# A change to a kernel

A Trainium2 kernel in raw Bass. Each change is traced through the code before it is run; then its result is given, and at the end why.

## The inputs

From the reference program:

~~~python
kernel_name = 'mk_recurrent_d1_jaxref_r8_f6554f'
_drawn_inputs = setup_inputs
def setup_inputs(seed: int=0):
    np.random.seed(seed)
    _w = jnp.asarray
    def _L0_attn_setup():
        import jax, jax.numpy as jnp
        import numpy as np
        B, L, D = (2, 256, 256)
        H, G, E = (16, 4, 128)
        KV = H // G
        OUT = D
        key = jax.random.key(seed)
        ks = jax.random.split(key, 12)
        s_in = 1.0 / np.sqrt(D)
        s_o = 1.0 / np.sqrt(H * E)
        return {'x': jax.random.normal(ks[0], (B, L, D), jnp.float32), 'Wq': jax.random.normal(ks[1], (D, H * E), jnp.float32) * s_in, 'bq': jnp.zeros((H * E,), jnp.float32), 'Wk': jax.random.normal(ks[2], (D, KV * E), jnp.float32) * s_in, 'bk': jnp.zeros((KV * E,), jnp.float32), 'Wv': jax.random.normal(ks[3], (D, KV * E), jnp.float32) * s_in, 'bv': jnp.zeros((KV * E,), jnp.float32), 'Wo': jax.random.normal(ks[4], (H * E, OUT), jnp.float32) * s_o, 'bo': jnp.zeros((OUT,), jnp.float32), 'gamma': jnp.ones((OUT,), jnp.float32), 'beta': jnp.zeros((OUT,), jnp.float32)}
    _L0_attn_in = _L0_attn_setup()
    def _L0_ffn_setup():
        import jax, jax.numpy as jnp
        import numpy as np
        HIDDEN = 256
        INTER = 1024
        BATCH, LOCAL_SEQ = (2, 512)
        key = jax.random.key(seed)
        k1, k2, k3 = jax.random.split(key, 3)
        h_shard = jax.random.normal(k1, (BATCH, LOCAL_SEQ, HIDDEN), dtype=jnp.float32)
        w_gate_up = jax.random.normal(k2, (2 * INTER, HIDDEN), dtype=jnp.float32) * 0.02
        w_down = jax.random.normal(k3, (HIDDEN, INTER), dtype=jnp.float32) * 0.02
        return {'h_shard': h_shard, 'w_gate_up': w_gate_up, 'w_down': w_down}
    _L0_ffn_in = _L0_ffn_setup()
    _d = {'L0_attn_x': _L0_attn_in['x'], 'L0_attn_Wq': _L0_attn_in['Wq'], 'L0_attn_bq': _L0_attn_in['bq'], 'L0_attn_Wk': _L0_attn_in['Wk'], 'L0_attn_bk': _L0_attn_in['bk'], 'L0_attn_Wv': _L0_attn_in['Wv'], 'L0_attn_bv': _L0_attn_in['bv'], 'L0_attn_Wo': _L0_attn_in['Wo'], 'L0_attn_bo': _L0_attn_in['bo'], 'L0_attn_gamma': _L0_attn_in['gamma'], 'L0_attn_beta': _L0_attn_in['beta'], 'L0_ffn_w_gate_up': _L0_ffn_in['w_gate_up'], 'L0_ffn_w_down': _L0_ffn_in['w_down']}
    _x0 = _d['L0_attn_x']
    _d['L0_attn_x'] = jax.random.normal(jax.random.fold_in(jax.random.key(seed), 1), (4, 512, 256), dtype=_x0.dtype)
    del _x0
    return _d
def setup_inputs(seed=0):
    import zlib
    import numpy as np
    out = dict(_drawn_inputs(seed))
    spreads = {'L0_attn_bq': (0.0, 0.8),
     'L0_attn_bk': (0.0, 0.8),
     'L0_attn_bv': (0.0, 0.8),
     'L0_attn_bo': (0.0, 0.8),
     'L0_attn_gamma': (1.0, 0.6),
     'L0_attn_beta': (0.0, 0.8)}
    factors = {'L0_attn_Wq': 8.0,
     'L0_attn_Wk': 8.0,
     'L0_attn_Wv': 8.0,
     'L0_attn_Wo': 8.0,
     'L0_ffn_w_gate_up': 2.798}
    for name, (base, spread) in spreads.items():
        noise = np.random.default_rng([zlib.crc32(name.encode()), seed]).standard_normal(out[name].shape)
        drawn = base * np.exp(spread * noise) if base else spread * noise
        out[name] = jnp.asarray(drawn.astype(out[name].dtype))
    for name, factor in factors.items():
        out[name] = (out[name] * factor).astype(out[name].dtype)
    return out
~~~

## The kernel

This version passes the check below. Parts that the changes do not touch are left out, as marked.

~~~python
import math
from contextlib import ExitStack
import numpy as np
import concourse.bass as bass
from concourse import mybir
F32 = mybir.dt.float32
F32R = mybir.dt.float32r
ALU = mybir.AluOpType
ACT = mybir.ActivationFunctionType
P = 128
B, L, D = 4, 512, 256
H, KV, E = 16, 4, 128
G = H // KV
F = 1024
DC = D // P
FC = F // P
T = L // P
EPS = 1e-5
SCALE = 1.0 / math.sqrt(E)
MASK = -1e9 / SCALE
BIG = 3.0e38
# ... lines 22 to 27 stand in the diff
SEGMENT = """
s1.0 t3.0 o s1.1 t3.1 s1.2 p3.0 t3.2 s1.3 s0.0 p3.1 t3.3 s0.1 p3.2 s0.2
t2.0 s0.3 p3.3 V t2.1 K p2.0 o t2.2 Q0 W Q1 Q2 p2.1
t1.0 p2.2 t1.1 S3.0 Q3 p1.0 S3.1 o p1.1
t0.0 S3.2 S3.3 o S2.0 S2.1 S2.2 p0.0 S2.3
"""
LAST_SEGMENT = """
s1.0 t3.0 o t3.1 s1.1 p3.0 t3.2 s1.2 s1.3 p3.1 s0.0 s0.1 t3.3 p3.2 s0.2 s0.3
t2.0 p3.3 t2.1 t2.2 p2.0
t1.0 p2.1 o p2.2 t1.1
t0.0 p1.0 o p1.1 o p0.0
"""
ROW_END_ACT = (("gelu", "s0.0"),)
ROW_END_DVE = (("statistics", "t2.1"), ("norm", "t2.2"))
ROW_END_POOL = (("residual", "s1.3"), ("root", "s0.0"), ("out0", "s0.3"), ("out1", "s0.3"), ("out2", "s0.3"),
# ... lines 43 to 61 left out
def segment(kv, last=False, text=None):
    pending = kv * T - 1
    for word in (text or (LAST_SEGMENT if last else SEGMENT)).split():
        kind, rest = word[0].lower(), word[1:]
        of = kv + 1 if word[0] in "KVWQS" else kv
        if kind == "q":
            yield kind, of, int(rest)
        elif kind in "kvw":
            yield kind, of
        elif kind == "o":
# ... lines 72 to 74 left out
        else:
            t, i = map(int, rest.split("."))
# ... lines 77 to 95 left out
def proj_index(step):
    return step[1] * PROJ_OF_KV + PROJ.index(step[0].upper() + "".join(map(str, step[2:])))
def highs_done(step):
    return step[1] * (PROJ_OF_KV - 1) + sum(w != "V" for w in PROJ[:proj_index(step) % PROJ_OF_KV + 1])
def ring(last=False):
# ... lines 101 to 108 left out
def pair_index(u, j):
    return kv_of(u) * PAIRS_OF_KV + sum(tile + 1 for tile in range(tile_of(u) + 1, T)) + j
# ... lines 111 to 130 left out
        before = steps[i - 1] if i else ("start",)
        if before[0] in ("k", "w", "q", "t") or before[0] == "p" and before[2] == tile_of(before[1]):
# ... lines 133 to 137 left out
def build(nc, x, wq, wk, wv, wo, wgu, wd, bqkv, rows, ident_in, mask_in, g_scratch, out):
    ctx = ExitStack()
    def sb(name, shape, dt=F32, stack=ctx):
        return stack.enter_context(nc.sbuf_tensor(name, shape, dt))
    def pb(name, shape, stack=ctx):
        return stack.enter_context(nc.psum_tensor(name, shape, F32))
    def sem(name):
        return ctx.enter_context(nc.semaphore(name))
    def pair(name, shape, stack=ctx):
        return [sb(f"{name}_{part}", shape, F32R, stack) for part in ("hi", "lo")]
    def f32(ap):
        return ap.bitcast(F32)
    x_v = x.rearrange("b (t p) d -> b p t d", p=P)
    out_v = out.rearrange("b (t p) d -> b p t d", p=P)
    g_v = g_scratch.rearrange("b (t p) d -> b p t d", p=P)
    wq_s = pair("wq", [P, DC, H * E])
    wk_s = pair("wk", [P, DC, KV * E])
    wv_s = pair("wv", [P, DC, KV * E])
    wo_s = pair("wo", [P, H, D])
    xnT = pair("xnT", [P, DC, B * L])
    norm = sb("norm", [P, B * T, 2])
    bias = sb("bias", [P, H + 2 * KV])
    rowc = sb("rowc", [P, 3, D])
    ident = sb("ident", [P, P])
    mask = sb("mask", [P, L])
    neghalf = sb("neghalf", [P, T])
    warm = sb("warm", [P, 1])
    bo_row, gamma_row, beta_row = (rowc[:, i, :] for i in range(3))
    early = ExitStack()
# ... lines 167 to 177 stand in the diff
    hid = sb("hid", [P, 2, L], F32, early)
    g_out = sb("g_out", [P, T, D], F32, early)
    early.close()
    qT = [pair(f"qT{g}", [P, L]) for g in range(G)]
    kT = pair("kT", [P, L])
    q_first = sb("q_first", [P, G, P])
    k_first = sb("k_first", [P, P])
    vT = sb("vT", [P, L])
    v_s = [pair(f"v{i}", [P, T, E]) for i in range(2)]
    probs = [sb(f"probs{t}", [P, G, (t + 1) * P]) for t in range(T)]
    pT = [pair(f"pT{i}", [P, G * P]) for i in range(2)]
    cT = pair("cT", [P, G * P])
    y = sb("y", [P, T, D])
    least = sb("least", [P, UNITS, G])
    total = sb("total", [P, UNITS, G])
    inv = sb("inv", [P, UNITS, G])
    x_b = sb("x_b", [P, T, D])
    g_b = sb("g_b", [P, T, D])
    xn_b = sb("xn_b", [P, T, D])
    res = sb("res", [P, T, D])
    stats3 = sb("stats3", [P, T, 6])
    mv3 = sb("mv3", [P, T, 2])
    ve3 = sb("ve3", [P, T])
    rstd3 = sb("rstd3", [P, T])
# ... lines 202 to 209 stand in the diff
    ctx_ps = down_ps[:, 2, :]
    y_ps = down_ps[:, 3, 0:D]
# ... lines 212 to 218 stand in the diff
    ffn_hi, ffn_split_dve, ffn_split_pool = sem("ffn_hi"), sem("ffn_split_dve"), sem("ffn_split_pool")
    attn_hi, attn_split = sem("attn_hi"), sem("attn_split")
    stats_done, aggr_done, var_made, rstd_made = (
        sem("stats_done"), sem("aggr_done"), sem("var_made"), sem("rstd_made"))
    xn_made, xT_done, xT_hi, xT_split = sem("xn_made"), sem("xT_done"), sem("xT_hi"), sem("xT_split")
    gate_done, up_done, gate_silu, hid_made, hid_hi, hid_split = (
        sem("gate_done"), sem("up_done"), sem("gate_silu"), sem("hid_made"), sem("hid_hi"), sem("hid_split"))
    down_done, g_made, g_stored = sem("down_done"), sem("g_made"), sem("g_stored")
    g_free = sem("g_free")
    proj_done, proj_hi, proj_split = sem("proj_done"), sem("proj_hi"), sem("proj_split")
    scores_done, masked, exp_done, inv_made, probs_made = (
        sem("scores_done"), sem("masked"), sem("exp_done"), sem("inv_made"), sem("probs_made"))
    probsT_done, probsT_hi, probsT_split = sem("probsT_done"), sem("probsT_hi"), sem("probsT_split")
    ctx_done, ctx_hi, ctx_split = sem("ctx_done"), sem("ctx_hi"), sem("ctx_split")
    y_done, y_added = sem("y_done"), sem("y_added")
    x_b_in, g_b_in, xn_b_made, gelu_done, res_made = (
        sem("x_b_in"), sem("g_b_in"), sem("xn_b_made"), sem("gelu_done"), sem("res_made"))
    stats3_done, aggr3_done, var3_made, rstd3_made, z_made, out_made, out_stored, pool_chain = (
        sem("stats3_done"), sem("aggr3_done"), sem("var3_made"), sem("rstd3_made"), sem("z_made"),
        sem("out_made"), sem("out_stored"), sem("pool_chain"))
    table_warm = sem("table_warm")
    tile_gelu, tile_var, tile_root, tile_normed, tile_chain_pool, tile_chain_dve, tile_out_pool, tile_out_dve, tile_scaled = (
        sem("tile_gelu"), sem("tile_var"), sem("tile_root"), sem("tile_normed"), sem("tile_chain_pool"),
        sem("tile_chain_dve"), sem("tile_out_pool"), sem("tile_out_dve"), sem("tile_scaled"))
    wgu_v = wgu.rearrange("(c p) (g n) -> p c g n", p=P, g=2)
    wd_v = wd.rearrange("(c p) n -> p c n", p=P)
    wq_v = wq.rearrange("(c p) n -> p c n", p=P)
    wk_v = wk.rearrange("(c p) n -> p c n", p=P)
# ... lines 247 to 261 stand in the diff
        pieces.append([(wq_v[:, c:c + 1, :], (0, H * E, 1), [w[:, c:c + 1, :] for w in wq_s])])
    for i in range(2):
# ... lines 264 to 271 stand in the diff
    DVE_TILES = (1, 0)
    def raw_view(k, at):
        start, width, n = at
        return raw[k % RAW_SLOTS][:, start:start + width].rearrange("p (a n) -> p a n", a=n)
    def parts():
        n = 0
        for k, piece in enumerate(pieces):
# ... lines 279 to 310 stand in the diff
            sp.dma_start(g_v[b], g_out[:]).then_inc(g_stored, 16)
            sp.wait_ge(g_stored, 16 * b + 16)
            sp.sem_inc(g_free, 1)
        sp.wait_ge(down_done, B)
        for b in range(B):
            sp.dma_start(x_b[:], x_v[b]).then_inc(x_b_in, 16)
            sp.dma_start(g_b[:], g_v[b]).then_inc(g_b_in, 16)
            if b < B - 1:
                sp.wait_ge(out_made, 2 * b + 2)
                sp.dma_start(out_v[b], res[:]).then_inc(out_stored, 16)
                sp.wait_ge(out_stored, 16 * b + 16)
        for t in (3, 1, 2, 0):
            if t in POOL_TILES:
                sp.wait_ge(tile_out_pool, POOL_TILES.index(t) + 1)
            else:
                sp.wait_ge(tile_out_dve, DVE_TILES.index(t) + 1)
            sp.dma_start(out_v[B - 1][:, t, :], res[:, t, :]).then_inc(out_stored, 16)
        sp.wait_ge(out_stored, 16 * (B - 1 + T))
    @block.gpsimd
# ... lines 330 to 370 stand in the diff
            pool.wait_ge(gelu_done, b + 1)
            pool.wait_ge(xn_b_made, b + 1)
            nc.gpsimd.tensor_tensor(res[:], res[:], xn_b[:], ALU.add).then_inc(res_made, 1)
        def root(b):
            pool.wait_ge(var3_made, b + 1)
            nc.gpsimd.tensor_tensor(rstd3[:], ve3[:], neghalf[:], ALU.pow).then_inc(rstd3_made, 1)
        def out_piece(i):
            op, half = divmod(i, 2)
            tiles = slice(half * T // 2, (half + 1) * T // 2)
            other, how = ((over_tiles(gamma_row), ALU.mult), (over_tiles(beta_row), ALU.add),
                          (g_b[:, tiles], ALU.mult), (x_b[:, tiles], ALU.add))[op]
            def work(b):
                if i == 0:
                    pool.wait_ge(z_made, b + 1)
                    pool.wait_ge(g_b_in, 16 * b + 16)
# ... lines 386 to 391 left out
        def steps(b, order, ends=()):
            for step in order:
                if step[0] == "s":
                    _, u, g = step
                    pool.wait_ge(inv_made, b * SCORES_ALL + u * G + g + 1)
                    p = probs[tile_of(u)][:, g, :]
                    nc.gpsimd.tensor_tensor(p, p, inv[:, u % UNITS, g:g + 1].to_broadcast([P, (tile_of(u) + 1) * P]),
                                            ALU.mult).then_inc(probs_made, 1)
# ... lines 400 to 402 left out
        with pool.Fori(0, B - 1) as b:
# ... lines 404 to 406 left out
        for kv in range(1, KV):
            steps(B - 1, segment(kv, last=kv == KV - 1))
        def tile_root_of(t):
            pool.wait_ge(tile_var, T - t)
            nc.gpsimd.tensor_tensor(rstd3[:, t:t + 1], ve3[:, t:t + 1], neghalf[:, 0:1], ALU.pow).then_inc(tile_root, 1)
        def tile_end(t):
            n = POOL_TILES.index(t)
            pool.wait_ge(tile_normed, n + 1)
            pool.wait_ge(g_b_in, 16 * B)
            r = res[:, t, :]
            for i, (other, op) in enumerate(((gamma_row, ALU.mult), (beta_row, ALU.add), (g_b[:, t, :], ALU.mult))):
                nc.gpsimd.tensor_tensor(r, r, other, op).then_inc(tile_chain_pool, 1)
                pool.wait_ge(tile_chain_pool, 3 * n + i + 1)
            nc.gpsimd.tensor_tensor(r, r, x_b[:, t, :], ALU.add).then_inc(tile_out_pool, 1)
        tile_root_of(3)
        tile_end(3)
        tile_root_of(2)
        tile_root_of(1)
        tile_root_of(0)
        tile_end(2)
    @block.scalar
    def _(act):
# ... lines 429 to 440 stand in the diff
        def hid_high(b, c):
            act.wait_ge(hid_made, b * FC + c + 1)
            nc.scalar.activation(hidT[c % 2][0][:], hid[:, c % 2], ACT.Copy).then_inc(hid_hi, 1)
# ... lines 444 to 472 stand in the diff
            nc.scalar.activation(res[:], y[:], ACT.Gelu).then_inc(gelu_done, 1)
        def tile_gelu_of(u):
            act.wait_ge(x_b_in, 16 * B)
            act.wait_ge(y_added, (B - 1) * UNITS + u + 1)
            t = tile_of(u)
            nc.scalar.activation(res[:, t, :], y[:, t, :], ACT.Gelu).then_inc(tile_gelu, 1)
        def steps(b, order, ends=(), end=False):
            for step in scalar_steps(order):
                if step[0] in "kwq":
                    ps = ring_ps[banks[step][0]]
                    n = proj_index(step)
                    kv = step[1] % KV
                    act.wait_ge(proj_done, b * PROJ_ALL + n + 1)
                    if step[0] == "k":
# ... lines 487 to 490 left out
                    elif step[0] == "q":
# ... lines 492 to 496 left out
                    else:
                        nc.scalar.activation(v_s[kv % 2][0][:].rearrange("p t e -> p (t e)"), ps,
                                             ACT.Copy).then_inc(proj_hi, 1)
                elif step[0] == "s":
                    _, u, g = step
# ... lines 502 to 505 left out
                elif step[0] == "t":
                    r = pair_index(*step[1:])
                    act.wait_ge(probsT_done, b * PAIRS + r + 1)
                    ps, (hi, _) = transposed(step, end)
                    nc.scalar.activation(hi[:], ps, ACT.Copy).then_inc(probsT_hi, 1)
                elif step[0] == "p" and step[2] == tile_of(step[1]):
                    act.wait_ge(ctx_done, b * UNITS + step[1] + 1)
                    nc.scalar.activation(cT[0][:], ctx_ps, ACT.Copy).then_inc(ctx_hi, 1)
                behind_word(ends, {"gelu": gelu}, b, step)
                if end:
                    works_behind(LAST_ACT, {"gelu": tile_gelu_of}, step)
        steps(0, segment(-1, text=FIRST))
        silu_out(B - 1)
        steps(0, segment(-1, text=AHEAD))
        steps(0, segment(0))
        with act.Fori(0, B - 1) as b:
            for kv in range(1, KV):
                steps(b, segment(kv))
            steps(b, segment(KV), ROW_END_ACT)
        for kv in range(1, KV - 1):
            steps(B - 1, segment(kv))
        steps(B - 1, segment(KV - 1, last=True), end=True)
        tile_gelu_of(LAST + 3)
# ... lines 529 to 559 stand in the diff
                    dve.wait_ge(ffn_hi, n + 1)
                    nc.vector.tensor_tensor(lo, raw_view(k, at), f32(hi), ALU.subtract).then_inc(ffn_split_dve, 1)
        def hid_part(b, c):
            dve.wait_ge(up_done, b * FC + c + 1)
            dve.wait_ge(gate_silu, b * FC + c + 1)
            nc.vector.tensor_tensor(hid[:, c % 2], gate[:, c % 2], up_ps[c % 2], ALU.mult).then_inc(hid_made, 1)
        def hid_low(b, c):
# ... lines 567 to 596 stand in the diff
                dve.wait_ge(probsT_hi, b * PAIRS + r + 1)
                ps, (hi, lo) = transposed(step, end)
                nc.vector.tensor_tensor(lo[:], ps, f32(hi[:]), ALU.subtract).then_inc(probsT_split, 1)
            elif step[0] in "kwq":
                ps = ring_ps[banks[step][0]]
                kv = step[1] % KV
                dve.wait_ge(proj_hi, b * (PROJ_ALL - KV) + highs_done(step))
                if step[0] == "w":
                    hi, lo = (w[:].rearrange("p t e -> p (t e)") for w in v_s[kv % 2])
                    nc.vector.tensor_tensor(lo, ps, f32(hi), ALU.subtract).then_inc(proj_split, 1)
                else:
                    h = H + kv if step[0] == "k" else step[2] * KV + kv
                    hi, lo = kT if step[0] == "k" else qT[step[2]]
                    nc.vector.scalar_tensor_tensor(lo[:], ps, bias[:, h:h + 1], f32(hi[:]),
                                                   ALU.add, ALU.subtract).then_inc(proj_split, 1)
            else:
                dve.wait_ge(ctx_hi, b * UNITS + step[1] + 1)
                hi, lo = cT
                nc.vector.tensor_tensor(lo[:], ctx_ps, f32(hi[:]), ALU.subtract).then_inc(ctx_split, 1)
        def xn_again(b):
            dve.wait_ge(x_b_in, 16 * b + 16)
            for t in range(T):
                at = norm[:, bass.ds(b * T + t, 1), :]
                last = nc.vector.tensor_scalar(xn_b[:, t, :], x_b[:, t, :], at[:, 0, 0:1], at[:, 0, 1:2],
                                               ALU.subtract, ALU.mult)
            last.then_inc(xn_b_made, 1)
        def statistics(b):
            dve.wait_ge(res_made, b + 1)
            for t in range(T):
                last = nc.vector.bn_stats(stats3[:, t, :], res[:, t, :])
            last.then_inc(stats3_done, 1)
            dve.wait_ge(stats3_done, b + 1)
            nc.vector.memset(ve3[:], EPS)
            for t in range(T):
                last = nc.vector.bn_aggr(mv3[:, t, :], stats3[:, t, :])
            last.then_inc(aggr3_done, 1)
            dve.wait_ge(aggr3_done, b + 1)
            nc.vector.tensor_tensor(ve3[:], mv3[:, :, 1], ve3[:], ALU.add).then_inc(var3_made, 1)
        def norm_again(b):
            dve.wait_ge(rstd3_made, b + 1)
            for t in range(T):
                last = nc.vector.tensor_scalar(res[:, t, :], res[:, t, :], mv3[:, t, 0:1], rstd3[:, t:t + 1],
                                               ALU.subtract, ALU.mult)
            last.then_inc(z_made, 1)
        def tile_statistics(u):
            i, t = u - LAST, tile_of(u)
            dve.wait_ge(tile_gelu, i + 1)
            nc.vector.tensor_tensor(res[:, t, :], res[:, t, :], xn_b[:, t, :], ALU.add).then_inc(tile_chain_dve, 1)
            dve.wait_ge(tile_chain_dve, i * 3 + 1)
            nc.vector.bn_stats(stats3[:, t, :], res[:, t, :]).then_inc(tile_chain_dve, 1)
            dve.wait_ge(tile_chain_dve, i * 3 + 2)
            nc.vector.bn_aggr(mv3[:, t, :], stats3[:, t, :]).then_inc(tile_chain_dve, 1)
            dve.wait_ge(tile_chain_dve, i * 3 + 3)
            nc.vector.tensor_scalar(ve3[:, t:t + 1], mv3[:, t, 1:2], EPS, None, ALU.add).then_inc(tile_var, 1)
        def tile_output(u):
# ... lines 652 to 654 left out
            if t in POOL_TILES:
                nc.vector.tensor_scalar(r, r, mv3[:, t, 0:1], rstd3[:, t:t + 1],
                                        ALU.subtract, ALU.mult).then_inc(tile_normed, 1)
                return
            done = 3 * DVE_TILES.index(t)
            dve.wait_ge(g_b_in, 16 * B)
            nc.vector.scalar_tensor_tensor(r, r, mv3[:, t, 0:1], gamma_row, ALU.subtract, ALU.mult).then_inc(tile_scaled, 1)
            dve.wait_ge(tile_scaled, done + 1)
            nc.vector.scalar_tensor_tensor(r, r, rstd3[:, t:t + 1], beta_row, ALU.mult, ALU.add).then_inc(tile_scaled, 1)
            dve.wait_ge(tile_scaled, done + 2)
            nc.vector.tensor_tensor(r, r, g_b[:, t, :], ALU.mult).then_inc(tile_scaled, 1)
            dve.wait_ge(tile_scaled, done + 3)
            nc.vector.tensor_tensor(r, r, x_b[:, t, :], ALU.add).then_inc(tile_out_dve, 1)
        def steps(b, order, ends=(), row_ends=(), end=False):
            of = banks_last if end else banks
            for step in vector_steps(order):
                if step[0] == "masked":
                    _, u, g = step
# ... lines 673 to 677 left out
                    nc.vector.tensor_tensor_reduce(
                        out=probs[t][:, g, :], in0=ps[:, 0:(t + 1) * P],
                        in1=mask[:, (T - 1 - t) * P:], scale=-SCALE, scalar=BIG, op0=ALU.add, op1=ALU.min,
                        accum_out=least[:, u % UNITS, g:g + 1]).then_inc(masked, 1)
                elif step[0] == "inv":
                    _, u, g = step
                    dve.wait_ge(exp_done, b * SCORES_ALL + u * G + g + 1)
                    nc.vector.reciprocal(inv[:, u % UNITS, g:g + 1], total[:, u % UNITS, g:g + 1]).then_inc(inv_made, 1)
                elif step[0] == "low":
                    low_part(step[1], b, end)
                elif step[0] == "v":
# ... lines 689 to 692 left out
                    nc.vector.tensor_scalar(vT[:], ps, bias[:, h:h + 1], None,
                                            ALU.add).then_inc(proj_split, 1)
                else:
# ... lines 696 to 699 left out
                    nc.vector.tensor_tensor(y[:, t, :], y_ps, base, ALU.add).then_inc(y_added, 1)
                for at, work in ends:
                    if step == at:
# ... lines 703 to 706 left out
                behind_word(row_ends, {"statistics": statistics, "norm": norm_again}, b,
# ... lines 708 to 713 left out
        with dve.Fori(0, B - 1) as b:
            for kv in range(1, KV):
                steps(b, segment(kv), ((low_of(kv + 1, "k"), xn_again),) if kv == KV - 1 else ())
            steps(b, segment(KV), row_ends=ROW_END_DVE)
        for kv in range(1, KV - 1):
            steps(B - 1, segment(kv))
        steps(B - 1, segment(KV - 1, last=True), ((("masked", LAST + T - 1, 0), xn_again),), end=True)
        tile_output(LAST + 1)
        tile_statistics(LAST + 3)
        tile_output(LAST + 2)
        tile_output(LAST + 3)
    @block.tensor
    def _(pe):
        def product(dst, left, right, first, last):
            for i, (a, c) in enumerate(PASSES):
# ... lines 729 to 747 stand in the diff
                    first_pass, last_pass = k == 0 and n == 0, k == DC - 1 and n == len(PASSES) - 1
                    gate_mm = nc.tensor.matmul(gate_ps[c % 2], wgu_s[left][:, k, c * P:(c + 1) * P], tokens[right],
                                               start=first_pass, stop=last_pass)
                    up_mm = nc.tensor.matmul(up_ps[c % 2], wgu_s[left][:, k, F + c * P:F + (c + 1) * P], tokens[right],
                                             start=first_pass, stop=last_pass)
# ... lines 753 to 766 stand in the diff
            if before and before[0] == "s":
                pe.wait_ge(masked, b * SCORES_ALL + before[1] * G + before[2] + 1)
            elif before:
                pe.wait_ge(proj_split, b * PROJ_ALL + proj_index(before) + 1)
            return ring_ps[bank]
        def project(b, step):
            kind, kv = step[0], step[1]
            ps = ring_bank(b, step)
            if kind == "w":
                pe.wait_ge(proj_split, b * PROJ_ALL + proj_index(("v", kv)) + 1)
                for j in range(T):
                    last = nc.tensor.transpose(ps[:, j * P:(j + 1) * P], vT[:, j * P:(j + 1) * P], ident[:])
            else:
                w_s = {"k": wk_s, "v": wv_s, "q": wq_s}[kind]
                at = (step[2] * KV + kv % KV if kind == "q" else kv % KV) * E
                row = b + kv // KV
                for c in range(DC):
                    last = product(ps, [w[:, c, at:at + E] for w in w_s],
                                   [w[:, c, bass.ds(row * L, L)] for w in xnT], c == 0, c == DC - 1)
# ... lines 786 to 797 left out
        def transposes(b, u, j, end):
# ... lines 799 to 801 left out
            if pair_place(("t", u, j), end)[0]:
                pe.wait_ge(masked, B * SCORES_ALL)
            elif r >= 2:
                pe.wait_ge(probsT_split, b * PAIRS + r - 1)
            ps = transposed(("t", u, j), end)[0]
            for g in range(G):
                last = nc.tensor.transpose(ps[:, g * P:(g + 1) * P],
                                           probs[tile_of(u)][:, g, j * P:(j + 1) * P], ident[:])
# ... lines 810 to 828 left out
            last.then_inc(y_done, 1)
        def steps(b, order, end=False):
            of = banks_last if end else banks
            for step in order:
                if step[0] in "kvwq":
                    project(b, step)
                elif step[0] == "s":
                    scores(b, *step[1:], of)
                elif step[0] == "t":
                    transposes(b, *step[1:], end)
                elif step[0] == "p":
                    values(b, *step[1:], end)
                else:
                    output(b, step[1])
# ... lines 843 to 852 stand in the diff
                pe.wait_ge(attn_split, ALL_PARTS - FFN_PARTS)
                pe.wait_ge(const_in, 48)
                steps(0, segment(-1, text=FIRST))
            else:
                gate_next(b + 1)
# ... lines 858 to 868 stand in the diff
            ffn_row(b)
        ffn_row(B - 1, last=True)
        steps(0, segment(-1, text=AHEAD))
        pe.wait_ge(g_made, B)
        steps(0, segment(0))
        with pe.Fori(0, B - 1) as b:
            for kv in range(1, KV):
                steps(b, segment(kv))
            steps(b, segment(KV))
        for kv in range(1, KV):
            steps(B - 1, segment(kv, last=kv == KV - 1), end=kv == KV - 1)
    ctx.close()
def kernel(**inputs):
    import concourse.bacc as bacc
# ... lines 883 to 888 left out
    mask = np.zeros((P, L), np.float32)
    mask[:, L - P:] = np.where(keys[None, :] > keys[:, None], np.float32(MASK), np.float32(0))
    arrays = {
# ... lines 892 to 899 left out
        "rows": np.broadcast_to(np.stack([get("attn_bo"), get("attn_gamma"), get("attn_beta")]), (P, 3, D)),
        "ident": np.eye(P, dtype=np.float32),
# ... lines 902 to 906 left out
    g_scratch = nc.dram_tensor("g_scratch", (B, L, D), F32, kind="Internal").ap()
    out = nc.dram_tensor("out", (B, L, D), F32, kind="ExternalOutput").ap()
# ... lines 909 to 911 left out
~~~

## The check

Each version is built for the chip and then run in the instruction-level simulator with its race detector on. The run must end, and the outputs must be finite and agree with the reference within bounds. A version can fail by a data race, a semaphore race, a deadlock, NaN or inf, wrong values, a read of memory that it has not written, or a refusal by the build. The simulator fills memory that was never written with NaN and refuses most reads of bytes that still belong to an earlier tile. The race detector takes semaphore waits and drains, with what follows from them, as order. Queue order serves between TensorE's matmuls and transposes, except in the row-tile case below; on another engine it does not order a compute instruction's write after an earlier compute instruction's read, whatever the distance. It also counts as data races, when nothing orders them, two engines on one PSUM bank and 32-partition quadrant, reads included; two matmuls from different row tiles of one tiling mode into one bank and quadrant; and two Pool instructions in which different Q7 cores both read or both write the same 16 partitions, the cores being counted from each operand's start partition. A wait on an engine's compute instruction covers its earlier compute instructions. Most reads of SBUF or PSUM bytes last written under another tensor's name are refused, padding included.

## Change 1, to the kernel above

~~~diff
--- before.py
+++ after.py
@@ -22,6 +22,9 @@
 PASSES = ((0, 1), (1, 0), (0, 0))
 PIECE = 2048
 RAW_SLOTS = 2
+CLOCK_RUNS = 14
+TOKENS_AT = 5
+LEAD = 128
 MASK_LAG = (0, 0, 1, 1)
 EXP_LAG = (6, 3, 3, 2)
 INVERSE_LAG = (7, 6, 7, 3)
@@ -167,11 +170,12 @@
     wgu_s = pair("wgu", [P, DC, 2 * F], early)
     wd_s = pair("wd", [P, FC, D], early)
     raw = [sb(f"raw{i}", [P, PIECE], F32, early) for i in range(RAW_SLOTS)]
+    x_rows = sb("x_rows", [P, (B - 1) * T, D], F32, early)
+    xn = sb("xn", [P, T, D], F32, early)
+    stats1 = sb("stats1", [P, T, 6], F32, early)
+    ve1 = sb("ve1", [P, T], F32, early)
     first = ExitStack()
-    xn = sb("xn", [P, 2, T, D], F32, first)
-    x_row = [sb(f"x_row{b}", [P, T, D], F32, first) for b in range(B)]
-    stats1 = sb("stats1", [P, B * T, 6], F32, first)
-    ve1 = sb("ve1", [P, B * T], F32, first)
+    clock = sb("clock", [P, L], F32R, first)
     first.close()
     hidT = [pair(f"hidT{i}", [P, L], early) for i in range(2)]
     gate = sb("gate", [P, 2, L], F32, early)
@@ -202,8 +206,8 @@
     bank = [pb(f"bank{i}", [P, 4, P]) for i in range(4)]
     down_ps = pb("down_ps", [P, T, L])
     flat = [b[:].rearrange("p a n -> p (a n)") for b in bank]
-    xT_ps = [flat[0:2], flat[2:4],
-             [down_ps[:, 0, :], down_ps[:, 1, :]], [down_ps[:, 2, :], down_ps[:, 3, :]]]
+    down_out = down_ps[:, 0:2, :].rearrange("p a (t d) -> p (a t) d", d=D)
+    xT_ps = [down_ps[:, 2, :], down_ps[:, 3, :]]
     gate_ps, up_ps = flat[0:2], flat[2:4]
     ring_ps = flat
     probsT_ps = [down_ps[:, 0, :], down_ps[:, 1, :]]
@@ -212,7 +216,8 @@
     def transposed(step, end):
         spare, slot = pair_place(step, end)
         return (ring_ps[slot], qT[slot]) if spare else (probsT_ps[slot], pT[slot])
-    x_in = [sem(f"x_in{b}") for b in range(B)]
+    x_tile_in = [sem(f"x_tile_in{t}") for t in range(T)]
+    x_in, lead_in, clock_tile = sem("x_in"), sem("lead_in"), sem("clock_tile")
     ident_loaded, const_in = sem("ident_loaded"), sem("const_in")
     raw_in = [sem(f"raw_in{i}") for i in range(RAW_SLOTS)]
     attn_in = [sem(f"attn_in{i}") for i in range(RAW_SLOTS)]
@@ -247,15 +252,18 @@
     wv_v = wv.rearrange("(c p) n -> p c n", p=P)
     wo_v = wo.rearrange("(h p) n -> p h n", p=P)
     half = F // 2
+    rest = half - LEAD
     pieces = []
-    def gate_up_cols(w, lo, c):
-        return w[:, c, :].rearrange("p (g n) -> p g n", g=2)[:, :, lo:lo + half]
-    for lo in (0, half):
-        pieces.append([(wgu_v[:, c, :, lo:lo + half], (c * 2 * half, 2 * half, 2),
-                        [gate_up_cols(w, lo, c) for w in wgu_s]) for c in range(DC)])
-        if lo == 0:
-            pieces.append([(wd_v[:, i:i + FC // 2, :], (i * D, FC // 2 * D, FC // 2),
-                            [w[:, i:i + FC // 2, :] for w in wd_s]) for i in (0, FC // 2)])
+    def gate_up_cols(w, lo, n, c):
+        return w[:, c, :].rearrange("p (g n) -> p g n", g=2)[:, :, lo:lo + n]
+    pieces.append([(wgu_v[:, c, :, 0:LEAD], (c * 2 * LEAD, 2 * LEAD, 2),
+                    [gate_up_cols(w, 0, LEAD, c) for w in wgu_s]) for c in range(DC)]
+                  + [(wgu_v[:, c, :, LEAD:half], (DC * 2 * LEAD + c * 2 * rest, 2 * rest, 2),
+                      [gate_up_cols(w, LEAD, rest, c) for w in wgu_s]) for c in range(DC)])
+    pieces.append([(wd_v[:, i:i + FC // 2, :], (i * D, FC // 2 * D, FC // 2),
+                    [w[:, i:i + FC // 2, :] for w in wd_s]) for i in (0, FC // 2)])
+    pieces.append([(wgu_v[:, c, :, half:F], (c * 2 * half, 2 * half, 2),
+                    [gate_up_cols(w, half, half, c) for w in wgu_s]) for c in range(DC)])
     pieces.append([(wk_v, (0, DC * KV * E, DC), [w[:, :, :] for w in wk_s]),
                    (wv_v, (DC * KV * E, DC * KV * E, DC), [w[:, :, :] for w in wv_s])])
     for c in range(DC):
@@ -264,8 +272,10 @@
         hs = slice(i * H // 2, (i + 1) * H // 2)
         pieces.append([(wo_v[:, hs, :], (0, H // 2 * D, H // 2), [w[:, hs, :] for w in wo_s])])
     FFN_PIECES = 3
-    DVE_PARTS = (0, 4, 5)
-    POOL_PARTS = (1, 2, 3)
+    LEAD_PARTS = DC
+    DVE_PARTS = (0, 1, 3, 4)
+    POOL_PARTS = (2, 5, 6, 7)
+    ROOTS_AT = (10, 13)
     FFN_PARTS = sum(len(p) for p in pieces[:FFN_PIECES])
     ALL_PARTS = sum(len(p) for p in pieces)
     POOL_TILES = (3, 2)
@@ -279,32 +289,50 @@
             for _, at, dst in piece:
                 yield n, k, at, dst
                 n += 1
-    def landed(eng, k):
+    def landed(eng, k, lead=False):
+        if lead:
+            eng.wait_ge(lead_in, 16 * LEAD_PARTS)
+            return
         loaded, start = (raw_in, 0) if k < FFN_PIECES else (attn_in, FFN_PIECES)
         eng.wait_ge(loaded[k % RAW_SLOTS], 16 * sum(
-            len(pieces[i]) for i in range(start, k + 1) if i % RAW_SLOTS == k % RAW_SLOTS))
+            len(pieces[i]) - (LEAD_PARTS if i == 0 else 0)
+            for i in range(start, k + 1) if i % RAW_SLOTS == k % RAW_SLOTS))
     banks, banks_last = ring(), ring(last=True)
     block = ctx.enter_context(nc.Block())
     @block.sync
     def _(sp):
-        def load_piece(k):
-            for src, at, _ in pieces[k]:
+        def load_piece(k, skip=0):
+            for src, at, _ in pieces[k][skip:]:
                 sp.dma_start(raw_view(k, at), src).then_inc(raw_in[k % RAW_SLOTS], 16)
         def load_tokens(b):
-            sp.dma_start(x_row[b][:], x_v[b]).then_inc(x_in[b], 16)
-        load_tokens(0)
+            sp.dma_start(x_rows[:, (b - 1) * T:b * T, :], x_v[b]).then_inc(x_in, 16)
+        for t in range(T):
+            sp.dma_start(x_rows[:, (B - 2) * T + t, :], x_v[0][:, t, :]).then_inc(x_tile_in[t], 16)
+        load_piece(0, skip=LEAD_PARTS)
+        load_piece(1)
         load_tokens(1)
-        sp.dma_start(ident[:], ident_in).then_inc(ident_loaded, 16)
-        load_piece(0)
-        load_tokens(2)
-        load_tokens(3)
-        load_piece(1)
         sp.dma_start(mask[:], mask_in).then_inc(const_in, 16)
         sp.dma_start(bias[:], bqkv).then_inc(const_in, 16)
         sp.dma_start(rowc[:], rows).then_inc(const_in, 16)
-        sp.wait_ge(ffn_split_dve, 1)
+        sp.wait_ge(ffn_split_dve, 3)
         sp.wait_ge(ffn_split_pool, 1)
         load_piece(2)
+        sp.wait_ge(x_in, 16)
+        load_tokens(2)
+        sp.wait_ge(x_in, 32)
+        sp.wait_ge(xn_made, T)
+        load_tokens(3)
+        def load_attention(k):
+            for src, at, _ in pieces[k]:
+                sp.dma_start(raw_view(k, at), src).then_inc(attn_in[k % RAW_SLOTS], 16)
+        sp.wait_ge(ffn_split_dve, len(DVE_PARTS))
+        sp.wait_ge(ffn_split_pool, 2)
+        load_attention(FFN_PIECES)
+        sp.wait_ge(ffn_split_pool, len(POOL_PARTS))
+        load_attention(FFN_PIECES + 1)
+        for k in range(FFN_PIECES + RAW_SLOTS, len(pieces)):
+            sp.wait_ge(attn_split, sum(len(p) for p in pieces[FFN_PIECES:k - RAW_SLOTS + 1]))
+            load_attention(k)
         sp.sem_inc(g_free, 1)
         for b in range(B):
             sp.wait_ge(g_made, b + 1)
@@ -330,41 +358,26 @@
     def _(pool):
         nc.gpsimd.memset(neghalf[:], -0.5).then_inc(pool_chain, 1)
         pool.wait_ge(pool_chain, 1)
-        def root1(b):
-            pool.wait_ge(var_made, b + 1)
-            nc.gpsimd.tensor_tensor(norm[:, b * T:(b + 1) * T, 1], ve1[:, b * T:(b + 1) * T], neghalf[:],
-                                    ALU.pow).then_inc(rstd_made, 1)
         def ffn_low(part):
             for n, k, at, (hi, lo) in parts():
                 if n == part:
                     pool.wait_ge(ffn_hi, n + 1)
                     nc.gpsimd.tensor_tensor(lo, raw_view(k, at), f32(hi), ALU.subtract).then_inc(ffn_split_pool, 1)
+        def root1(b):
+            pool.wait_ge(var_made, b + 1)
+            nc.gpsimd.tensor_tensor(norm[:, b * T:(b + 1) * T, 1], ve1[:], neghalf[:], ALU.pow).then_inc(rstd_made, 1)
         root1(0)
+        for part in POOL_PARTS:
+            ffn_low(part)
         root1(1)
-        ffn_low(POOL_PARTS[0])
-        root1(2)
-        root1(3)
-        for part in POOL_PARTS[1:]:
-            ffn_low(part)
-        def load_piece(k):
-            for src, at, _ in pieces[k]:
-                pool.dma_start(raw_view(k, at), src).then_inc(attn_in[k % RAW_SLOTS], 16)
-        pool.wait_ge(ffn_split_pool, len(POOL_PARTS))
-        load_piece(FFN_PIECES)
-        pool.wait_ge(ffn_split_dve, len(DVE_PARTS))
-        load_piece(FFN_PIECES + 1)
-        done_parts = FFN_PARTS
         for n, k, at, (hi, lo) in parts():
             if k >= FFN_PIECES:
                 landed(pool, k)
                 nc.gpsimd.tensor_copy(hi, raw_view(k, at)).then_inc(attn_hi, 1)
                 pool.wait_ge(attn_hi, n - FFN_PARTS + 1)
                 nc.gpsimd.tensor_tensor(lo, raw_view(k, at), f32(hi), ALU.subtract).then_inc(attn_split, 1)
-                if n + 1 == done_parts + len(pieces[k]):
-                    done_parts = n + 1
-                    if k + RAW_SLOTS < len(pieces):
-                        pool.wait_ge(attn_split, done_parts - FFN_PARTS)
-                        load_piece(k + RAW_SLOTS)
+                if n in ROOTS_AT:
+                    root1(2 + ROOTS_AT.index(n))
         def over_tiles(row):
             return row.rearrange("p (a n) -> p a n", a=1).to_broadcast([P, T // 2, D])
         def residual(b):
@@ -429,12 +442,12 @@
         def ffn_high(*which):
             for n, k, at, (hi, lo) in parts():
                 if n in which:
-                    landed(act, k)
+                    landed(act, k, n < LEAD_PARTS)
                     nc.scalar.activation(hi, raw_view(k, at), ACT.Copy).then_inc(ffn_hi, 1)
         def xT_high(b):
             for c in range(DC):
                 act.wait_ge(xT_done, b * DC + c + 1)
-                nc.scalar.activation(xnT[0][:, c, b * L:(b + 1) * L], xT_ps[b][c], ACT.Copy).then_inc(xT_hi, 1)
+                nc.scalar.activation(xnT[0][:, c, bass.ds(b * L, L)], xT_ps[c], ACT.Copy).then_inc(xT_hi, 1)
         def gate_part(b, c):
             act.wait_ge(gate_done, b * FC + c + 1)
             nc.scalar.activation(gate[:, c % 2], gate_ps[c % 2], ACT.Silu).then_inc(gate_silu, 1)
@@ -444,29 +457,39 @@
         def silu_out(b):
             act.wait_ge(g_free, b + 1)
             act.wait_ge(down_done, b + 1)
-            nc.scalar.activation(g_out[:], down_ps[:, :, 0:D], ACT.Silu).then_inc(g_made, 1)
+            nc.scalar.activation(g_out[:], down_out, ACT.Silu).then_inc(g_made, 1)
+        act.dma_start(ident[:], ident_in).then_inc(ident_loaded, 16)
+        for src, at, _ in pieces[0][:LEAD_PARTS]:
+            act.dma_start(raw_view(0, at), src).then_inc(lead_in, 16)
         act.wait_ge(table_warm, 1)
         nc.scalar.activation(warm[:], warm[:], ACT.Silu).then_inc(table_warm, 1)
         ffn_high(0, 1)
         xT_high(0)
-        xT_high(1)
+        ffn_high(2, 3)
         gate_part(0, 0)
-        ffn_high(2, 3)
-        xT_high(2)
-        xT_high(3)
+        ffn_high(4)
         hid_high(0, 0)
         for c in range(1, FC):
             gate_part(0, c)
             hid_high(0, c)
             if c == 1:
-                ffn_high(4, 5)
-        with act.Fori(1, B) as b:
+                ffn_high(5)
+            if c == 2:
+                ffn_high(6, 7)
+            if c == TOKENS_AT:
+                xT_high(1)
+        def ffn_row(b, last=False):
             gate_part(b, 0)
             silu_out(b - 1)
             for c in range(FC):
                 if c:
                     gate_part(b, c)
                 hid_high(b, c)
+                if c == TOKENS_AT and not last:
+                    xT_high(b + 1)
+        with act.Fori(1, B - 1) as b:
+            ffn_row(b)
+        ffn_row(B - 1, last=True)
         def gelu(b):
             act.wait_ge(x_b_in, 16 * b + 16)
             act.wait_ge(y_added, b * UNITS + UNITS)
@@ -529,31 +552,40 @@
     @block.vector
     def _(dve):
         nc.vector.memset(warm[:], 0.0).then_inc(table_warm, 1)
-        def mean_and_variance(b):
-            dve.wait_ge(x_in[b], 16)
+        nc.vector.memset(f32(clock[:]), 0.0).then_inc(clock_tile, 1)
+        def tokens(b, t):
+            return x_rows[:, bass.ds(((b - 1) * T if not isinstance(b, int) or b else (B - 2) * T) + t, 1), :][:, 0, :]
+        def norm_of(b, t):
+            return norm[:, bass.ds(b * T + t, 1), :][:, 0, :]
+        def mean_and_variance(b, first=False):
+            if not first:
+                dve.wait_ge(x_in, 16 * b)
             for t in range(T):
-                last = nc.vector.bn_stats(stats1[:, b * T + t, :], x_row[b][:, t, :])
+                if first:
+                    dve.wait_ge(x_tile_in[t], 16)
+                last = nc.vector.bn_stats(stats1[:, t, :], tokens(b, t))
             last.then_inc(stats_done, 1)
             dve.wait_ge(stats_done, b + 1)
-            for t in range(b * T, (b + 1) * T):
-                last = nc.vector.bn_aggr(norm[:, t, :], stats1[:, t, :])
+            for t in range(T):
+                last = nc.vector.bn_aggr(norm_of(b, t), stats1[:, t, :])
             last.then_inc(aggr_done, 1)
             dve.wait_ge(aggr_done, b + 1)
-            nc.vector.tensor_scalar(ve1[:, b * T:(b + 1) * T], norm[:, b * T:(b + 1) * T, 1], EPS, None,
-                                    ALU.add).then_inc(var_made, 1)
-        def normalise(b):
+            nc.vector.tensor_scalar(ve1[:], norm[:, bass.ds(b * T, T), 1], EPS, None, ALU.add).then_inc(var_made, 1)
+        def normalise(b, first=False):
             dve.wait_ge(rstd_made, b + 1)
-            if b >= 2:
-                dve.wait_ge(xT_done, (b - 1) * DC)
+            if not first:
+                dve.wait_ge(xT_done, b * DC)
             for t in range(T):
-                last = nc.vector.tensor_scalar(xn[:, b % 2, t, :], x_row[b][:, t, :], norm[:, b * T + t, 0:1],
-                                               norm[:, b * T + t, 1:2], ALU.subtract, ALU.mult)
-            last.then_inc(xn_made, 1)
+                at = norm_of(b, t)
+                last = nc.vector.tensor_scalar(xn[:, t, :], tokens(b, t), at[:, 0:1], at[:, 1:2],
+                                               ALU.subtract, ALU.mult)
+                if first or t == T - 1:
+                    last.then_inc(xn_made, 1)
         def xT_low(b):
             for c in range(DC):
                 dve.wait_ge(xT_hi, b * DC + c + 1)
-                part = [w[:, c, b * L:(b + 1) * L] for w in xnT]
-                nc.vector.tensor_tensor(part[1], xT_ps[b][c], f32(part[0]), ALU.subtract).then_inc(xT_split, 1)
+                part = [w[:, c, bass.ds(b * L, L)] for w in xnT]
+                nc.vector.tensor_tensor(part[1], xT_ps[c], f32(part[0]), ALU.subtract).then_inc(xT_split, 1)
         def ffn_low(*which):
             for n, k, at, (hi, lo) in parts():
                 if n in which:
@@ -567,30 +599,33 @@
             dve.wait_ge(hid_hi, b * FC + c + 1)
             nc.vector.tensor_tensor(hidT[c % 2][1][:], hid[:, c % 2], f32(hidT[c % 2][0][:]),
                                     ALU.subtract).then_inc(hid_split, 1)
-        mean_and_variance(0)
-        mean_and_variance(1)
-        normalise(0)
-        normalise(1)
+        def next_tokens(b, c):
+            if c == 1:
+                mean_and_variance(b + 1)
+            elif c == 3:
+                normalise(b + 1)
+            elif c == TOKENS_AT:
+                xT_low(b + 1)
+        mean_and_variance(0, first=True)
+        normalise(0, first=True)
+        ffn_low(0, 1)
         xT_low(0)
-        ffn_low(DVE_PARTS[0])
-        xT_low(1)
-        mean_and_variance(2)
-        mean_and_variance(3)
-        normalise(2)
-        normalise(3)
+        ffn_low(3)
         hid_part(0, 0)
-        xT_low(2)
-        xT_low(3)
+        ffn_low(4)
         hid_low(0, 0)
         for c in range(1, FC):
             hid_part(0, c)
             hid_low(0, c)
-            if c == 1:
-                ffn_low(*DVE_PARTS[1:])
-        with dve.Fori(1, B) as b:
+            next_tokens(0, c)
+        with dve.Fori(1, B - 1) as b:
             for c in range(FC):
                 hid_part(b, c)
                 hid_low(b, c)
+                next_tokens(b, c)
+        for c in range(FC):
+            hid_part(B - 1, c)
+            hid_low(B - 1, c)
         def low_part(step, b, end):
             if step[0] == "t":
                 r = pair_index(*step[1:])
@@ -729,19 +764,27 @@
                 ins = nc.tensor.matmul(dst, left[a], right[c], start=first and i == 0,
                                        stop=last and i == len(PASSES) - 1)
             return ins
-        def transpose_tokens(b):
-            pe.wait_ge(xn_made, b + 1)
-            for c in range(DC):
-                for t in range(T):
-                    last = nc.tensor.transpose(xT_ps[b][c][:, t * P:(t + 1) * P],
-                                               xn[:, b % 2, t, c * P:(c + 1) * P], ident[:])
-                last.then_inc(xT_done, 1)
+        def transpose_tokens(b, first=False):
+            if not first:
+                pe.wait_ge(xn_made, b + T)
+                pe.wait_ge(xT_split, b * DC)
+            for t in range(T):
+                if first:
+                    pe.wait_ge(xn_made, t + 1)
+                for c in range(DC):
+                    last = nc.tensor.transpose(xT_ps[c][:, t * P:(t + 1) * P], xn[:, t, c * P:(c + 1) * P], ident[:])
+                    if t == T - 1:
+                        last.then_inc(xT_done, 1)
         def gate_up(b, c, first=False):
             if c >= 2:
                 pe.wait_ge(hid_made, b * FC + c - 1)
-            if first and c in (0, FC // 2):
-                pe.wait_ge(ffn_split_dve, 1 if c == 0 else len(DVE_PARTS))
+            if first and c == 0:
+                pe.wait_ge(ffn_split_dve, LEAD_PARTS)
+            if first and c == 1:
+                pe.wait_ge(ffn_split_dve, LEAD_PARTS + 1)
                 pe.wait_ge(ffn_split_pool, 1)
+            if first and c == FC // 2:
+                pe.wait_ge(ffn_split_pool, len(POOL_PARTS))
             for k in range(DC):
                 tokens = [w[:, k, bass.ds(b * L, L)] for w in xnT]
                 for n, (left, right) in enumerate(PASSES):
@@ -753,14 +796,16 @@
             gate_mm.then_inc(gate_done, 1)
             up_mm.then_inc(up_done, 1)
         def down(b, c, first=False):
-            if first and c in (0, FC // 2):
-                pe.wait_ge(ffn_split_pool, 2 if c == 0 else len(POOL_PARTS))
+            if first and c == 0:
+                pe.wait_ge(ffn_split_dve, len(DVE_PARTS))
+            if first and c == FC // 2:
+                pe.wait_ge(ffn_split_pool, 2)
             pe.wait_ge(hid_split, b * FC + c + 1)
             for n, (left, right) in enumerate(PASSES):
                 for t in range(T):
-                    last = nc.tensor.matmul(down_ps[:, t, 0:D], hidT[c % 2][left][:, t * P:(t + 1) * P],
-                                            wd_s[right][:, c, :], start=c == 0 and n == 0,
-                                            stop=c == FC - 1 and n == len(PASSES) - 1)
+                    last = nc.tensor.matmul(down_out[:, t, :], hidT[c % 2][left][:, t * P:(t + 1) * P],
+                                            wd_s[right][:, c, :], start=c == 0 and n == 0 and t % 2 == 0,
+                                            stop=c == FC - 1 and n == len(PASSES) - 1, skip_group_check=True)
             return last
         def ring_bank(b, step, of=banks):
             bank, before = of[step]
@@ -843,10 +888,8 @@
         def ffn_row(b, first=False, last=False):
             for c in range(1, FC):
                 gate_up(b, c, first)
-                if first and c == 1:
-                    transpose_tokens(2)
-                    transpose_tokens(3)
-                    pe.wait_ge(xT_split, B * DC)
+                if c == TOKENS_AT and not last:
+                    transpose_tokens(b + 1)
                 down(b, c - 1, first)
             if last:
                 pe.wait_ge(hid_made, B * FC)
@@ -858,11 +901,14 @@
             down(b, FC - 1).then_inc(down_done, 1)
         def gate_next(b):
             pe.wait_ge(hid_made, b * FC - 1)
+            pe.wait_ge(xT_split, b * DC + DC)
             gate_up(b, 0)
+        pe.wait_ge(clock_tile, 1)
+        for _ in range(CLOCK_RUNS):
+            nc.tensor.matmul(gate_ps[1], clock[:, 0:P], clock[:], start=True, stop=True)
         pe.wait_ge(ident_loaded, 16)
-        transpose_tokens(0)
-        transpose_tokens(1)
-        pe.wait_ge(xT_split, 2 * DC)
+        transpose_tokens(0, first=True)
+        pe.wait_ge(xT_split, DC)
         gate_up(0, 0, first=True)
         ffn_row(0, first=True)
         with pe.Fori(1, B - 1) as b:
~~~

### Trace

1. The diff, hunk by hunk.
   - Constants `CLOCK_RUNS`, `TOKENS_AT = 5`, `LEAD = 128`.
   - SBUF: `x_rows` (three rows), `xn`, `stats1`, `ve1` move to `early`; `clock` goes into `first`.
   - PSUM: `down_out` packs four 256-column outputs into `down_ps` banks 0 and 1; `xT_ps` becomes `down_ps` banks 2 and 3.
   - Semaphores: `x_tile_in`, one `x_in`, `lead_in`, `clock_tile`.
   - Pieces: gate/up piece 0 is cut into four parts; piece 1 is `wd`; piece 2 is the other half of gate/up.
   - `DVE_PARTS`, `POOL_PARTS`, `ROOTS_AT = (10, 13)`; `landed` takes a lead flag.
   - SP: new load order, and the attention loads move here from Pool, ahead of `sp.sem_inc(g_free, 1)`.
   - Pool: no DMAs; `root1(2)` and `root1(3)` sit inside the attention split loop.
   - ACT, DVE, PE: the tokens of row b+1 are handled inside row b; warm-up matmuls are added.

2. Space. Persistent tensors: 32+8+8+32+32 = 112 KiB of pairs, plus norm 128, bias 96, rowc 3072, ident 512, mask 2048, neghalf 16 and warm 4 bytes, about 117.7 KiB. `early`: wgu 32, wd 16, raw 16, x_rows 12, xn 4, stats1/ve1 0.1, hidT 8, gate 4, hid 4, g_out 4 = 100.1 KiB. The sum is about 217.8 KiB, inside the 224 KiB of a partition but above the roughly 208 that the Trainium skill gives once the SWDGE descriptor carveout is taken. The new code issues no DMA from Pool, and the lines that construct the builder are left out, so whether a carveout applies cannot be read. This stays an open risk of a build refusal.

3. Is `clock` read under its own name? DVE memsets it, `clock_tile` reaches 1, and PE waits for that. It overlays `hidT0_hi`. ACT's first write there follows `hid_made`, hence `up_done`, hence PE's `gate_up(0,0)` after the clock matmuls, which the skill says complete in program order. Closed.

4. Does `down_out` accumulate correctly with two tiles in a bank? `start` holds for c=0, n=0 and t=0 or 2. That matmul clears the bank's bits; t=1 and t=3 find them clear and overwrite, and later passes add. This is the idiom of the Trainium skill's PSUM page: one `first_mm` per bank, disjoint columns. Row b's `down(b,0)` waits for `hid_split`, behind `hid_hi` of `hid_high(b,0)`, which ACT issues after `silu_out(b-1)`; the old sums are read first. Closed.

5. Raw slots. Lead parts occupy columns 0..511, the rest 512..2047 (768 each). Parts number 0-3 (piece 0), 4-5 (`wd`), 6-7, then `wk` 8, `wv` 9, `wq` 10 and 11, `wo` 12 and 13. `load_piece(2)` waits for DVE 3 (parts 0, 1, 3) and Pool 1 (part 2): slot 0 is free. `landed(0)` is 32, `landed(2)` is 64, the lead 32. Counts match.

6. Tokens. Row 0 lands in `x_rows` slot 2, rows 1 to 3 in slots 0 to 2. `load_tokens(3)` overwrites row 0 after `xn_made >= T`, which covers DVE's reads. SP's waits for 16 and 32 keep one load in flight on `x_in`. `xn_made` is 4 after row 0 and T+b after row b, which is PE's wait. Closed.

7. Row 0 by hand. PE `gate_up(0,0)` needs DVE parts 0, 1; `gate_up(0,1)` DVE 3 and Pool 1; `down(0,0)` DVE 4; `gate_up(0,4)` Pool 4, which needs ACT's `ffn_high(6,7)` at c=2. Pool then runs `root1(1)`, needing `var_made` 2 from DVE at c=1 of row 0. `normalise(1)` at c=3 finds `rstd_made` 2. Transposes at c=5 wait for `xn_made` 5 and `xT_split` 2. Row 0 proceeds.

8. Attention loads on SP. `load_attention(3)` and `(4)` go out once the FFN splits are done. The loop is k = 5, 6, 7:
   `sp.wait_ge(attn_split, sum(len(p) for p in pieces[FFN_PIECES:k - RAW_SLOTS + 1]))`.
   The values are 2 for k=5, 3 for k=6 and 4 for k=7 (parts 8, 9, 10, 11). Only after k=7 does SP reach `sp.sem_inc(g_free, 1)`.

9. Can Pool reach `attn_split` 4? It splits parts 8, 9, 10, giving 3. At n=10, `if n in ROOTS_AT` calls `root1(2)`, whose first line is `pool.wait_ge(var_made, b + 1)` with b=2: value 3. Part 11, the fourth, comes after that wait in Pool's stream.

10. Who raises `var_made` to 3? Rows 0 and 1 gave 2. The third is `mean_and_variance(2)`, which DVE reaches through `next_tokens(1, 1)` in its loop, after `hid_low(1,0)` and `hid_low(1,1)`. `hid_low(1,0)` waits for `hid_hi` 1·8+0+1 = 9.

11. Who raises `hid_hi` to 9? ACT in `ffn_row(1)`: `gate_part(1, 0)`, then `silu_out(0)`, then `hid_high(1, 0)`. `silu_out(0)` begins with `act.wait_ge(g_free, b + 1)`, value 1. No printed line but SP's raises `g_free`, and its first increment stands behind step 8.

12. The cycle: SP waits for `attn_split` 4 before `g_free`; Pool waits for `var_made` 3 before the fourth split; DVE waits for `hid_hi` 9 before `var_made` 3; ACT waits for `g_free` 1 before `hid_hi` 9. Could timing escape it? Every link is program order on one engine plus a fixed value, so no schedule does. Previously Pool issued these loads and all its roots preceded the attention splits, so SP reached `g_free` without them.

13. Remaining places: `gate_next(b+1)` waits for `xT_split` 2(b+1)+2, produced at c=5 of row b; the attention tensors over `x_rows` and `xn` are filled from DRAM only after `down_done` B. Neither fails earlier.

14. Weighing: the four-engine cycle at the start of row 1 is certain on every schedule once the kernel is built. A space refusal would come sooner but rests on a limit the printed lines do not fix. The forecast is a hang, with ACT in `silu_out(0)`, DVE in `hid_low(1,0)`, Pool in `root1(2)` and SP before piece 7.

Verdict before the run: it deadlocks (chance of passing: 3 in 100).

### Result

The version deadlocked.

~~~text
DeadlockException: Deadlock detected!
simulate(): machine quiescent with 53 timeline(s) still parked — deadlock:
  core 0 I-158: parked on SemWait { wait: SyncWait { sync_type: semaphore, id: 120, ant_name: Some("var_made"), wait_mode: sem_ge_imm, wait_value: Some(3), wait_reg: None }, receive_overhead_ns: 35 }
  core 0 I-1863: parked on SemWait { wait: SyncWait { sync_type: semaphore, id: 130, ant_name: Some("hid_hi"), wait_mode: sem_ge_reg, wait_value: None, wait_reg: Some("DVE_tmp_1857") }, receive_overhead_ns: 7 }
[cut]
~~~

## Trying a fix

Step 12 found this cycle. The wait for `var_made` 3 is Pool's in `root1(2)` (step 9); the register wait on `hid_hi`, its value not shown, fits DVE's in step 10. The message is cut before any line for ACT or SP.

~~~diff
--- before.py
+++ after.py
@@ -331,8 +331,8 @@
         sp.wait_ge(ffn_split_pool, len(POOL_PARTS))
         load_attention(FFN_PIECES + 1)
+        sp.sem_inc(g_free, 1)
         for k in range(FFN_PIECES + RAW_SLOTS, len(pieces)):
             sp.wait_ge(attn_split, sum(len(p) for p in pieces[FFN_PIECES:k - RAW_SLOTS + 1]))
             load_attention(k)
-        sp.sem_inc(g_free, 1)
         for b in range(B):
             sp.wait_ge(g_made, b + 1)
~~~

`g_free` 1 now precedes the `attn_split` waits, so ACT passes `silu_out(0)` and DVE raises `var_made` to 3. Pool then reaches split 4, and SP loads piece 7 and returns `g_free` 2 for row 2, where `var_made` 4 frees `root1(3)`. `g_out` has no earlier user, so the early credit is safe. No count or space changes. A race in rows 1 to 3 that the hang hid is the remaining risk. Chance of passing: 87 in 100.

The patched version passed the check.

The patched version passed, which confirms that the late first credit was the fault. No hidden race showed in rows 1 to 3, though it was not run on a chip. The patch cures the fault by moving one line; no wait, space or other part of the change is given up. The credit could equally stand earlier in SP's stream, for example before `def load_attention(k):`.

## Why change 1 failed

A first credit must not stand behind work that itself needs the credit; here the rule follows from each engine's program order and its fixed wait values. A chip would hang as well, because its engines wait on the same semaphores.

The trace in hindsight. The forecast of the trace was right, by the right cause. Steps 8 to 12 decided it, and their counts hold: 2, 3 and 4 for k = 5, 6, 7; `var_made` 3; `hid_hi` 9.

Step 13 is false in "the attention tensors over `x_rows` and `xn` are filled from DRAM". `x_rows` starts at 64 KiB of the early region. `cT` ends at 64.5 KiB there, so `y`, which DVE writes, lies over `x_rows` too. The patched version passed all the same.

Step 8 is loose in one point: `load_attention(3)` goes out after Pool's second FFN split, not its fourth. The cycle does not turn on it.

Step 2's doubt about space is settled: the failing version was built and ran. That doubt rested on left-out builder lines.

To carry over. When a change puts waits ahead of an increment that other engines need, such as the first credit of `g_free`, or reorders the work behind those waits, follow each of them through the other engines, and see whether one of them needs the increment itself.
